# A change to a kernel

A Trainium2 kernel in raw Bass. Each change is traced through the code before it is run; then its result is given, and at the end why.

## The inputs

From the reference program:

~~~python
kernel_name = 'mk_xattn_seq_d1_seqx_r2_e184a8'
~~~

The reference program's inputs, by name, type and shape:

~~~text
x: float32 [2, 2048, 640]
ctx_2048: float32 [2, 154, 1024]
L0_xattn_Wq: float32 [640, 640]
L0_xattn_Wk: float32 [640, 1024]
L0_xattn_Wv: float32 [640, 1024]
L0_xattn_Wk_ip: float32 [640, 1024]
L0_xattn_Wv_ip: float32 [640, 1024]
L0_xattn_Wo: float32 [640, 640]
L0_xattn_bo: float32 [640]
~~~

## The kernel

This version passes the check below.

~~~python
from contextlib import ExitStack
import numpy as np
import concourse.bass as bass
from concourse import mybir
ACT = mybir.ActivationFunctionType
ALU = mybir.AluOpType
AXIS = mybir.AxisListType
F32 = mybir.dt.float32
F32R = mybir.dt.float32r
P = 128
BATCHES, SEQ, C, CTX_C = 2, 2048, 640, 1024
HEADS, KEYS, BRANCHES = 20, 77, 2
D = C // HEADS
SCALE = float(np.float32(1.0) / np.sqrt(np.float32(D)))
GROUP = P // D
GROUPS = C // P
CTX_CHUNKS = CTX_C // P
N = 256
SUB = N // P
TILES = BATCHES * SEQ // N
STEPS = TILES // BATCHES
UNITS = TILES * GROUPS
BLK = BRANCHES * KEYS
SHIFT_ROW = 3 * D
STACK = SHIFT_ROW + BRANCHES
PASSES = 3
STEPS_OF_PRODUCT = PASSES * GROUPS
MAX_ITEMS = GROUP + 1
SPREAD_LAG = 5
OUT_LAG = 10
HALF = D // 2
WARM_UP = 7
PIECES = [(0, 1), (1, 2), (2, 4), (4, 6), (6, 8)]
DMA = 16
class Unit:
    def __init__(self, t, c):
        carry, c = divmod(c, GROUPS * BATCHES)
        self.t, self.c = t + carry, c
        self.batch, self.g = divmod(c, GROUPS)
        self.slot = c % 2
        self.fixed = isinstance(self.t, int)
    def plus(self, k):
        return Unit(self.t, self.c + k)
    def tile_plus(self, k):
        return Unit(self.t, self.c - self.g + k * GROUPS)
    def number(self, scale=1, plus=0):
        return self.t * (GROUPS * BATCHES * scale) + (self.c * scale + plus)
    def tile(self, scale=1, plus=0):
        return self.t * (BATCHES * scale) + (self.batch * scale + plus)
    def uses_of_slot(self, scale=1):
        return self.t * (GROUPS * BATCHES // 2 * scale) + (self.c // 2 + 1) * scale
    def exists(self):
        return not self.fixed or 0 <= self.t < STEPS
def wait(eng, sem, value):
    if not isinstance(value, int) or value > 0:
        eng.wait_ge(sem, value)
def build(nc, x_d, ctx_d, wq_d, wk_d, wv_d, wo_d, bo_d, out_d):
    with ExitStack() as stack:
        def sbuf(name, shape, dt=F32, scope=stack):
            return scope.enter_context(nc.sbuf_tensor(name, shape, dt))
        def psum(name):
            return stack.enter_context(nc.psum_tensor(name, [P, 512], F32))
        def sem(name):
            return stack.enter_context(nc.semaphore(name))
        wq_hi = sbuf("wq_hi", [P, GROUPS, C], F32R)
        wo_hi = sbuf("wo_hi", [P, GROUPS, C], F32R)
        with ExitStack() as raw:
            wq_raw = sbuf("wq_raw", [P, GROUPS, C], scope=raw)
            wo_raw = sbuf("wo_raw", [P, GROUPS, C], scope=raw)
        wq_lo = sbuf("wq_lo", [P, GROUPS, C], F32R)
        wo_lo = sbuf("wo_lo", [P, GROUPS, C], F32R)
        k_stack = sbuf("k_stack", [P, BRANCHES, HEADS, BATCHES, KEYS], F32R)
        k_heads = sbuf("k_heads", [P, GROUPS, BATCHES, BRANCHES, KEYS], F32R)
        v = sbuf("v", [P, BRANCHES, BATCHES, C])
        bo = sbuf("bo", [P, GROUPS])
        ident = sbuf("ident", [P, P])
        sum_first = sbuf("sum_first", [P, D])
        sum_one = sbuf("sum_one", [P, 2 * D])
        low_rows = sbuf("low_rows", [P, 1])
        spread = sbuf("spread", [P, GROUPS, GROUP, D], F32R)
        x_raw = sbuf("x_raw", [P, GROUPS, N])
        x_hi = sbuf("x_hi", [P, BATCHES, GROUPS, N], F32R)
        x_lo = sbuf("x_lo", [P, BATCHES, GROUPS, N], F32R)
        q_hi = sbuf("q_hi", [P, 2, N], F32R)
        q_stack = sbuf("q_stack", [P, 2, GROUP, N], F32R)
        row_max = sbuf("row_max", [P, 2, BRANCHES, GROUP, SUB])
        max_rows = sbuf("max_rows", [BRANCHES * SUB * GROUP, 2, P], F32R)
        with ExitStack() as before:
            stage = [sbuf(f"stage{i}", [P, CTX_CHUNKS * C], scope=before) for i in range(BRANCHES)]
            ctx = sbuf("ctx", [P, BRANCHES, CTX_CHUNKS, BATCHES, KEYS], scope=before)
        probs = sbuf("probs", [P, GROUP, BRANCHES * N])
        scaled = sbuf("scaled", [P, 2, BRANCHES * N])
        attn_hi = sbuf("attn_hi", [P, BATCHES, GROUPS, N], F32R)
        pv_sb = sbuf("pv_sb", [P, GROUPS, BRANCHES * N])
        attn_lo = sbuf("attn_lo", [P, BATCHES, GROUPS, N], F32R)
        res = sbuf("res", [P, GROUPS, N])
        inv = sbuf("inv", [P, BRANCHES * N])
        inv_parts = sbuf("inv_parts", [P, BRANCHES * N], F32R)
        y = sbuf("y", [P, 2, N])
        v_chan = [stage[0][:, (GROUP + 2) * BRANCHES * N + br * GROUPS * BATCHES * KEYS:][:, 0:GROUPS * BATCHES * KEYS]
                  .rearrange("p (g n) -> p g n", g=GROUPS) for br in range(BRANCHES)]
        q_ps = psum("q_ps")
        x_ps = psum("x_ps")
        a_ps = [psum("a_ps0"), psum("a_ps1")]
        b_ps = [psum("b_ps0"), psum("b_ps1")]
        pv_ps = psum("pv_ps")
        sum_ps = psum("sum_ps")
        x_loaded = sem("x_loaded")
        wq_loaded, wo_loaded = sem("wq_loaded"), sem("wo_loaded")
        bo_loaded = sem("bo_loaded")
        ctx_loaded = [[sem(f"ctx_loaded{br}_{n}") for n in range(len(PIECES))] for br in range(BRANCHES)]
        wk_loaded = [[sem(f"wk_loaded{br}_{n}") for n in range(len(PIECES))] for br in range(BRANCHES)]
        wv_loaded = [[sem(f"wv_loaded{br}_{n}") for n in range(len(PIECES))] for br in range(BRANCHES)]
        wq_hi_done, wq_lo_done = sem("wq_hi_done"), sem("wq_lo_done")
        wo_hi_done, wo_lo_done = sem("wo_hi_done"), sem("wo_lo_done")
        consts = sem("consts")
        low_rows_done = sem("low_rows_done")
        shift_done = sem("shift_done")
        rows_picked = sem("rows_picked")
        k_acc = sem("k_acc")
        k_hi_done = sem("k_hi_done")
        k_lo_done = sem("k_lo_done")
        k_copied = [sem(f"k_copied{n}") for n in range(2)]
        v_acc = sem("v_acc")
        v_kept = [sem(f"v_kept{n}") for n in range(2)]
        v_turned = sem("v_turned")
        v_done = [sem(f"v_done{n}") for n in range(2)]
        v_zeroed = sem("v_zeroed")
        probs_zeroed = sem("probs_zeroed")
        x_hi_done, x_lo_done = sem("x_hi_done"), sem("x_lo_done")
        q_acc = sem("q_acc")
        q_hi_done = sem("q_hi_done")
        q_top_done = sem("q_top_done")
        q_low_done = sem("q_low_done")
        q_third = [sem(f"q_third{s}") for s in range(2)]
        max_ready, max_turned_over = sem("max_ready"), sem("max_turned_over")
        first_max_ready = sem("first_max_ready")
        max_read = sem("max_read")
        max_in = [sem(f"max_in{s}") for s in range(2)]
        b_ready, b_drained = sem("b_ready"), sem("b_drained")
        pv_ready = sem("pv_ready")
        pv_drained = sem("pv_drained")
        inv_done = sem("inv_done")
        sums_ready = sem("sums_ready")
        inv_spread = sem("inv_spread")
        out_ready = sem("out_ready")
        scaled_done = sem("scaled_done")
        y_done = sem("y_done")
        y_added = sem("y_added")
        last_added = sem("last_added")
        attn_done = sem("attn_done")
        attn_hi_done, attn_lo_done = sem("attn_hi_done"), sem("attn_lo_done")
        res_loaded = [sem(f"res_loaded{m}") for m in range(GROUPS)]
        stored = sem("stored")
        INV_STEPS = BRANCHES + 2
        K_ITEMS = BRANCHES * GROUPS
        max_banks = [*b_ps, *a_ps]
        k_banks = [a_ps, b_ps]
        v_banks = [[pv_ps, sum_ps], b_ps]
        turn_banks = [x_ps, pv_ps, sum_ps]
        def group_cols(g):
            return slice(g // 2 * BATCHES * KEYS, (g // 2 + 1) * BATCHES * KEYS)
        LAST = Unit(STEPS - 1, GROUPS)
        last_out = [x_ps, pv_ps, x_ps, pv_ps, x_ps, *a_ps, *b_ps, q_ps]
        LAST_CHUNKS = [LAST.plus(m) for m in range(-GROUPS, GROUPS)]
        def last_place(c):
            return x_raw[:, c.g, :] if c.number() >= LAST.number() else res[:, c.g, :]
        block = stack.enter_context(nc.Block())
        def stages(emit):
            def pair(t):
                for c in range(GROUPS * BATCHES):
                    emit(Unit(t, c))
            pair(0)
            with emit.engine.Fori(1, STEPS - 1) as t:
                pair(t)
            pair(STEPS - 1)
        @block.sync
        def _(sp):
            def pieces(weights, br, loaded, parts=range(len(PIECES)), with_ctx=False):
                w = stage[br][:].rearrange("p (k c) -> p k c", k=CTX_CHUNKS)
                for n in parts:
                    first, end = PIECES[n]
                    if with_ctx:
                        sp.dma_start(ctx[:, br, first:end], ctx_d[:, br, first:end]).then_inc(ctx_loaded[br][n], DMA)
                    sp.dma_start(w[:, first:end], weights[br, :, first:end]).then_inc(loaded[br][n], DMA)
            pieces(wk_d, 0, wk_loaded, with_ctx=True)
            pieces(wk_d, 1, wk_loaded, with_ctx=True)
            sp.wait_ge(k_acc, 1)
            pieces(wv_d, 0, wv_loaded, range(3))
            sp.dma_start(wq_raw[:], wq_d).then_inc(wq_loaded, DMA)
            pieces(wv_d, 0, wv_loaded, range(3, 4))
            sp.dma_start(x_raw[:], x_d[0, 0]).then_inc(x_loaded, DMA)
            pieces(wv_d, 0, wv_loaded, range(4, len(PIECES)))
            sp.dma_start(bo[:], bo_d).then_inc(bo_loaded, DMA)
            sp.wait_ge(k_acc, 2)
            pieces(wv_d, 1, wv_loaded)
            sp.dma_start(wo_raw[:], wo_d).then_inc(wo_loaded, DMA)
            sp.wait_ge(x_lo_done, 1)
            sp.dma_start(x_raw[:], x_d[0, 1]).then_inc(x_loaded, DMA)
            def maxima(u):
                wait(sp, max_read, u.number(MAX_ITEMS, MAX_ITEMS))
                sp.dma_start(q_stack[SHIFT_ROW:STACK, u.slot].bitcast(F32),
                             max_rows[:, u.slot, :].bitcast(F32)).then_inc(max_in[u.slot], DMA)
            def store(c):
                wait(sp, y_added, c.number(1, 1))
                sp.dma_start(out_d[c.t, c.batch, :, c.g, :], res[:, c.g, :]).then_inc(stored, DMA)
            def load_residual(c):
                wait(sp, stored, c.number(DMA, (1 - GROUPS) * DMA))
                if c.fixed and c.number() == 0:
                    sp.wait_ge(v_acc, BRANCHES)
                sp.dma_start(res[:, c.g, :], x_d[c.t, c.batch, :, c.g, :]).then_inc(res_loaded[c.g], DMA)
            def third_block(u):
                wait(sp, q_top_done, u.number(1, 1))
                sp.dma_start(q_stack[2 * D:3 * D, u.slot].bitcast(F32),
                             q_stack[0:D, u.slot].bitcast(F32)).then_inc(q_third[u.slot], DMA)
            def emit(u):
                ahead = u.tile_plus(2)
                if u.plus(1).exists():
                    maxima(u.plus(1))
                if u.plus(2).exists():
                    third_block(u.plus(2))
                if u.plus(-OUT_LAG).exists():
                    store(u.plus(-OUT_LAG))
                if u.plus(GROUPS - OUT_LAG).exists():
                    load_residual(u.plus(GROUPS - OUT_LAG))
                if u.g == 2 and ahead.exists():
                    wait(sp, x_lo_done, u.tile(1, 2))
                    sp.dma_start(x_raw[:], x_d[ahead.t, ahead.batch]).then_inc(x_loaded, DMA)
            third_block(Unit(0, 0))
            maxima(Unit(0, 0))
            third_block(Unit(0, 1))
            emit.engine = sp
            stages(emit)
            for n, c in enumerate(LAST_CHUNKS):
                sp.wait_ge(last_added, n + 1)
                sp.dma_start(out_d[c.t, c.batch, :, c.g, :], last_place(c)).then_inc(stored, DMA)
            sp.wait_ge(stored, TILES * GROUPS * DMA)
        @block.gpsimd
        def _(pool):
            nc.gpsimd.memset(ident[:], 0.0).then_inc(consts, 1)
            pool.wait_ge(consts, 1)
            nc.gpsimd.affine_select(out=ident[:], in_=ident[:], compare_op=ALU.not_equal, fill=1.0, base=0,
                                    pattern=[[-1, P]], channel_multiplier=1).then_inc(consts, 1)
            nc.gpsimd.memset(sum_one[:], 0.0).then_inc(consts, 1)
            nc.gpsimd.memset(sum_first[:], 1.0).then_inc(consts, 1)
            pool.wait_ge(consts, 4)
            nc.gpsimd.memset(sum_one[:, D - 1:2 * D:HALF], 1.0).then_inc(consts, 1)
            for c in (0, HALF):
                nc.gpsimd.memset(sum_first[:, c + 1:c + GROUPS], 0.0).then_inc(consts, 1)
            nc.gpsimd.memset(spread[:].bitcast(F32), 0.0).then_inc(consts, 1)
            for step, row in enumerate((0, HALF)):
                pool.wait_ge(consts, 8 + step)
                nc.gpsimd.affine_select(out=spread[:], in_=spread[:], compare_op=ALU.not_equal, fill=1.0, base=-row,
                                        pattern=[[-1, GROUPS], [-D, GROUP], [0, D]],
                                        channel_multiplier=1).then_inc(consts, 1)
            def split_x(u):
                wait(pool, x_hi_done, u.tile(1, 1))
                nc.gpsimd.tensor_tensor(x_lo[:, u.batch], x_raw[:], x_hi[:, u.batch].bitcast(F32),
                                        ALU.subtract).then_inc(x_lo_done, 1)
            def add_branches(u):
                wait(pool, scaled_done, u.number(1, 1))
                s = u.slot
                nc.gpsimd.tensor_tensor(scaled[:, s, 0:N], scaled[:, s, 0:N], scaled[:, s, N:2 * N],
                                        ALU.add).then_inc(attn_done, 1)
            def attn_low(u):
                wait(pool, attn_hi_done, u.number(1, 1))
                nc.gpsimd.tensor_tensor(attn_lo[:, u.batch, u.g, :], scaled[:, u.slot, 0:N],
                                        attn_hi[:, u.batch, u.g, :].bitcast(F32), ALU.subtract).then_inc(attn_lo_done, 1)
            def add_residual(c):
                wait(pool, y_done, c.number(1, 1))
                wait(pool, res_loaded[c.g], c.tile(DMA, DMA))
                nc.gpsimd.tensor_tensor(res[:, c.g, :], y[:, c.slot, :], res[:, c.g, :], ALU.add).then_inc(y_added, 1)
            def emit(u):
                ahead, norm, chunk = u.tile_plus(1), u.plus(-SPREAD_LAG), u.plus(-OUT_LAG)
                if norm.plus(-1).exists():
                    if u.g == 1:
                        add_branches(norm.plus(-1))
                    attn_low(norm.plus(-1))
                if norm.exists() and u.g != 0:
                    add_branches(norm)
                if u.g == 1 and ahead.exists() and not (u.fixed and u.number() == 1):
                    split_x(ahead)
                if chunk.exists():
                    add_residual(chunk)
            split_x(Unit(0, 0))
            split_x(Unit(0, GROUPS))
            emit.engine = pool
            stages(emit)
            attn_low(LAST.plus(-1))
            add_branches(LAST)
            for g in range(GROUPS):
                if g + 1 < GROUPS:
                    add_branches(LAST.plus(g + 1))
                attn_low(LAST.plus(g))
        @block.scalar
        def _(act):
            def q_high(u):
                wait(act, q_acc, u.number(1, 1))
                wait(act, max_ready, u.number(1, -1))
                wait(act, q_low_done, u.number(1, -1))
                nc.scalar.activation(q_hi[:, u.slot, :], q_ps[:, 0:N], ACT.Copy).then_inc(q_hi_done, 1)
            def q_top(u):
                wait(act, b_ready, u.number(GROUP, -GROUP))
                wait(act, q_hi_done, u.number(1, 1))
                for j in range(GROUP):
                    done = nc.scalar.activation(q_stack[0:D, u.slot, j, :],
                                                q_hi[j * D:(j + 1) * D, u.slot, :].bitcast(F32), ACT.Copy)
                done.then_inc(q_top_done, 1)
            def exp(u, j):
                wait(act, b_ready, u.number(GROUP, j + 1))
                if j == 0:
                    wait(act, pv_ready, u.number())
                nc.scalar.activation(probs[0:KEYS, j, :], b_ps[j % 2][0:KEYS, :], ACT.Exp).then_inc(b_drained, 1)
            def keep_pv(u):
                wait(act, pv_ready, u.number(1, 1))
                wait(act, scaled_done, u.number(1, 1 - SPREAD_LAG))
                nc.scalar.activation(pv_sb[:, u.g, :], pv_ps[:], ACT.Copy).then_inc(pv_drained, 1)
            def split_x(u):
                wait(act, x_loaded, u.tile(DMA, DMA))
                wait(act, q_acc, u.number(1, -GROUPS))
                nc.scalar.activation(x_hi[:, u.batch], x_raw[:], ACT.Copy).then_inc(x_hi_done, 1)
            def add_bias(c):
                wait(act, out_ready, c.number(1, 1))
                nc.scalar.activation(y[:, c.slot, :], x_ps[:, 0:N], ACT.Identity, bias=bo[:, c.g:c.g + 1]).then_inc(y_done, 1)
            def attn_high(u):
                wait(act, attn_done, u.number(1, 1))
                nc.scalar.activation(attn_hi[:, u.batch, u.g, :], scaled[:, u.slot, 0:N], ACT.Copy).then_inc(attn_hi_done, 1)
            def emit(u):
                ahead, nxt = u.tile_plus(2), u.plus(2)
                norm, chunk = u.plus(-1 - SPREAD_LAG), u.plus(-OUT_LAG)
                exp(u, 0)
                exp(u, 1)
                if u.plus(-1).exists():
                    keep_pv(u.plus(-1))
                exp(u, 2)
                if norm.exists() and u.g != 1:
                    attn_high(norm)
                exp(u, 3)
                if nxt.exists():
                    q_high(nxt)
                    q_top(nxt)
                if norm.exists() and u.g == 1:
                    attn_high(norm)
                if chunk.exists():
                    add_bias(chunk)
                if u.g == GROUPS - 1 and ahead.exists():
                    split_x(ahead)
                if u.fixed and u.number() == 0:
                    split_x(Unit(0, GROUPS))
                if u.fixed and u.number() in range(GROUPS):
                    weight_high(wo_hi[:, u.g], wo_raw[:, u.g], wo_loaded, wo_hi_done)
            def weight_high(hi, raw, loaded, done):
                act.wait_ge(loaded, DMA)
                nc.scalar.activation(hi, raw, ACT.Copy).then_inc(done, 1)
            def keys_high(item):
                br, g = divmod(item, GROUPS)
                act.wait_ge(k_acc, br + 1)
                if g >= 2:
                    act.wait_ge(k_lo_done, item - 1)
                nc.scalar.activation(k_heads[:, g, :, br, :],
                                     k_banks[br][g % 2][:, group_cols(g)].rearrange("p (b n) -> p b n", b=BATCHES),
                                     ACT.Copy, scale=SCALE).then_inc(k_hi_done, 1)
            def keys_top(item):
                br, g = divmod(item, GROUPS)
                act.wait_ge(k_hi_done, item + 1)
                for j in range(GROUP):
                    nc.scalar.activation(k_stack[0:D, br, g * GROUP + j],
                                         k_heads[j * D:(j + 1) * D, g, :, br, :].bitcast(F32),
                                         ACT.Copy).then_inc(k_copied[0], 1)
            def keep_v(br):
                act.wait_ge(v_acc, br + 1)
                nc.scalar.activation(v_chan[br][:, 0::2],
                                     v_banks[br][0][:, 0:3 * BATCHES * KEYS].rearrange("p (g n) -> p g n", g=3),
                                     ACT.Copy).then_inc(v_kept[0], 1)
            def place_v(item):
                br, g = divmod(item, GROUPS)
                act.wait_ge(v_turned, item + 1)
                nc.scalar.activation(v[0:KEYS, br, :, g * P:(g + 1) * P],
                                     turn_banks[item % 3][0:KEYS, 0:BATCHES * P].rearrange("p (b c) -> p b c", b=BATCHES),
                                     ACT.Copy).then_inc(v_done[0], 1)
            act.wait_ge(consts, 2)
            act.wait_ge(shift_done, 1)
            for br in range(BRANCHES):
                nc.scalar.activation(k_stack[SHIFT_ROW:STACK, br], k_stack[SHIFT_ROW:STACK, br].bitcast(F32), ACT.Copy,
                                     scale=ident[SHIFT_ROW:STACK, SHIFT_ROW + br:SHIFT_ROW + br + 1]).then_inc(rows_picked, 1)
            text_items, ip_items = range(GROUPS), range(GROUPS, K_ITEMS)
            for item in text_items:
                keys_high(item)
            for item in text_items:
                keys_top(item)
            for item in ip_items:
                keys_high(item)
            weight_high(wq_hi[:], wq_raw[:], wq_loaded, wq_hi_done)
            split_x(Unit(0, 0))
            for item in ip_items:
                keys_top(item)
            keep_v(0)
            q_high(Unit(0, 0))
            q_top(Unit(0, 0))
            act.wait_ge(v_zeroed, 1)
            for item in range(0, GROUPS, 2):
                place_v(item)
            keep_v(1)
            q_high(Unit(0, 1))
            for item in range(GROUPS + 1, K_ITEMS, 2):
                place_v(item)
            q_top(Unit(0, 1))
            act.wait_ge(probs_zeroed, 1)
            act.wait_ge(bo_loaded, DMA)
            emit.engine = act
            stages(emit)
            keep_pv(LAST.plus(GROUPS - 1))
            for g in range(-1, GROUPS):
                attn_high(LAST.plus(g))
        @block.vector
        def _(dve):
            nc.vector.memset(k_stack[SHIFT_ROW:STACK].bitcast(F32), -1.0).then_inc(shift_done, 1)
            nc.vector.memset(v[64:P], 0.0).then_inc(v_zeroed, 1)
            dve.wait_ge(consts, 2)
            nc.vector.tensor_reduce(low_rows[:], ident[:].rearrange("p (j d) -> p j d", j=GROUP)[:, :, HALF:], AXIS.XY,
                                    ALU.add, negate=True).then_inc(low_rows_done, 1)
            def weight_low(hi, raw, lo, hi_done, count, done):
                dve.wait_ge(hi_done, count)
                nc.vector.tensor_tensor(lo, raw, hi.bitcast(F32), ALU.subtract).then_inc(done, 1)
            def q_low(u):
                wait(dve, q_hi_done, u.number(1, 1))
                wait(dve, b_ready, u.number(GROUP, -GROUP))
                for j in range(GROUP):
                    rows = slice(j * D, (j + 1) * D)
                    done = nc.vector.tensor_tensor(q_stack[D:2 * D, u.slot, j, :], q_ps[rows, 0:N],
                                                   q_hi[rows, u.slot, :].bitcast(F32), ALU.subtract)
                done.then_inc(q_low_done, 1)
            def max_piece(u, j, bank):
                if not (u.fixed and u.number() == 0):
                    wait(dve, max_ready, u.number(1, 1))
                nc.vector.tensor_reduce(row_max[:, u.slot, :, j, :].rearrange("p r s -> p s r"),
                                        bank[:, 0:SUB * BLK].rearrange("p (s r n) -> p s r n", s=SUB, r=BRANCHES),
                                        AXIS.X, ALU.max).then_inc(max_read, 1)
            def max_turned(u):
                wait(dve, max_turned_over, u.number(1, 1))
                wait(dve, max_in[u.slot], u.uses_of_slot(DMA) - DMA)
                nc.vector.tensor_copy(max_rows[:, u.slot, :],
                                      a_ps[0][0:BRANCHES * SUB * GROUP, 0:P]).then_inc(max_read, 1)
            def invert_branch(u, br):
                wait(dve, sums_ready, u.tile(1, 1))
                half = slice(br * N, (br + 1) * N)
                nc.vector.reciprocal(inv[:, half], sum_ps[:, half]).then_inc(inv_done, 1)
            def split_inverse(u):
                wait(dve, inv_spread, u.number())
                wait(dve, inv_done, u.tile(INV_STEPS, BRANCHES))
                nc.vector.tensor_copy(inv_parts[:], inv[:]).then_inc(inv_done, 1)
                wait(dve, inv_done, u.tile(INV_STEPS, BRANCHES + 1))
                nc.vector.scalar_tensor_tensor(out=inv_parts[:], in0=inv_parts[:].bitcast(F32), scalar=low_rows[:],
                                               in1=inv[:], op0=ALU.mult, op1=ALU.add).then_inc(inv_done, 1)
            def normalise(u, bank=a_ps[1]):
                wait(dve, inv_spread, u.number(1, 1))
                wait(dve, pv_drained, u.number(1, 1))
                wait(dve, attn_lo_done, u.number(1, -1))
                nc.vector.tensor_tensor(scaled[:, u.slot, :], bank[:], pv_sb[:, u.g, :],
                                        ALU.mult).then_inc(scaled_done, 1)
            def finish_last(n):
                c = LAST_CHUNKS[n]
                dve.wait_ge(out_ready, c.number(1, 1))
                if c.number() < LAST.number():
                    dve.wait_ge(res_loaded[c.g], c.tile(DMA, DMA))
                nc.vector.scalar_tensor_tensor(out=last_place(c), in0=last_out[n][:, 0:N], scalar=bo[:, c.g:c.g + 1],
                                               in1=last_place(c), op0=ALU.add, op1=ALU.add).then_inc(last_added, 1)
            def emit(u):
                norm, nxt, ahead, before = u.plus(-SPREAD_LAG), u.plus(1), u.plus(2), u.tile_plus(-1)
                inverting = u.g == 0 and before.exists()
                if inverting:
                    invert_branch(before, 0)
                if nxt.exists():
                    max_turned(nxt)
                if inverting:
                    invert_branch(before, 1)
                if u.g == 1 and norm.exists():
                    normalise(norm.plus(-1))
                if u.g != 0 and norm.exists():
                    normalise(norm)
                if ahead.exists():
                    q_low(ahead)
                    for j in (0, 1):
                        max_piece(ahead, j, max_banks[j])
                if inverting:
                    split_inverse(before)
                if ahead.exists():
                    for j in (2, 3):
                        max_piece(ahead, j, max_banks[j])
                if u.fixed and u.number() in range(GROUPS):
                    weight_low(wo_hi[:, u.g], wo_raw[:, u.g], wo_lo[:, u.g], wo_hi_done, u.g + 1, wo_lo_done)
            def keys_low(item):
                br, g = divmod(item, GROUPS)
                dve.wait_ge(k_hi_done, item + 1)
                for j in range(GROUP):
                    rows = slice(j * D, (j + 1) * D)
                    done = nc.vector.scalar_tensor_tensor(
                        out=k_stack[2 * D:3 * D, br, g * GROUP + j],
                        in0=k_banks[br][g % 2][rows, group_cols(g)].rearrange("p (b n) -> p b n", b=BATCHES),
                        scalar=SCALE, in1=k_heads[rows, g, :, br, :].bitcast(F32), op0=ALU.mult, op1=ALU.subtract)
                done.then_inc(k_lo_done, 1)
            def keys_second(item):
                br, g = divmod(item, GROUPS)
                for j in range(GROUP):
                    nc.vector.tensor_copy(k_stack[D:2 * D, br, g * GROUP + j],
                                          k_heads[j * D:(j + 1) * D, g, :, br, :].bitcast(F32)).then_inc(k_copied[1], 1)
            def keep_v(br):
                dve.wait_ge(v_acc, br + 1)
                nc.vector.tensor_copy(v_chan[br][:, 1::2],
                                      v_banks[br][1][:, 0:2 * BATCHES * KEYS].rearrange("p (g n) -> p g n", g=2)
                                      ).then_inc(v_kept[1], 1)
            def place_v(item):
                br, g = divmod(item, GROUPS)
                dve.wait_ge(v_turned, item + 1)
                nc.vector.tensor_copy(v[0:KEYS, br, :, g * P:(g + 1) * P],
                                      turn_banks[item % 3][0:KEYS, 0:BATCHES * P].rearrange("p (b c) -> p b c", b=BATCHES)
                                      ).then_inc(v_done[1], 1)
            text_items, ip_items = range(GROUPS), range(GROUPS, K_ITEMS)
            for item in text_items:
                keys_low(item)
            for item in text_items:
                keys_second(item)
            for item in ip_items:
                keys_low(item)
            weight_low(wq_hi[:], wq_raw[:], wq_lo[:], wq_hi_done, 1, wq_lo_done)
            for item in ip_items:
                keys_second(item)
            keep_v(0)
            q_low(Unit(0, 0))
            nc.vector.memset(probs[64:P], 0.0).then_inc(probs_zeroed, 1)
            for j in range(GROUP):
                dve.wait_ge(first_max_ready, j // 2 + 1)
                max_piece(Unit(0, 0), j, a_ps[j % 2])
            dve.wait_ge(v_zeroed, 1)
            max_turned(Unit(0, 0))
            for item in range(1, GROUPS, 2):
                place_v(item)
            keep_v(1)
            place_v(GROUPS)
            q_low(Unit(0, 1))
            for item in range(GROUPS + 2, K_ITEMS, 2):
                place_v(item)
            for j in range(GROUP):
                max_piece(Unit(0, 1), j, max_banks[j])
            dve.wait_ge(bo_loaded, DMA)
            dve.wait_ge(low_rows_done, 1)
            emit.engine = dve
            stages(emit)
            for br in range(BRANCHES):
                invert_branch(LAST, br)
            split_inverse(LAST)
            finish_last(0)
            normalise(LAST, sum_ps)
            for n in (1, 2):
                finish_last(n)
            for g in (1, 2, 3):
                normalise(LAST.plus(g), sum_ps)
                if g + 2 < GROUPS:
                    finish_last(g + 2)
            normalise(LAST.plus(4), sum_ps)
            for n in range(GROUPS, 2 * GROUPS):
                finish_last(n)
        @block.tensor
        def _(pe):
            LAST_CHUNK = PASSES * (GROUPS - 1)
            def product_step(n, out, hi, lo, moving_hi, moving_lo):
                kind, k = divmod(n, GROUPS - 1) if n < LAST_CHUNK else (n - LAST_CHUNK, GROUPS - 1)
                return nc.tensor.matmul(out, (lo if kind == 1 else hi)(k), (moving_lo if kind == 2 else moving_hi)(k),
                                        start=(n == 0), stop=(n == STEPS_OF_PRODUCT - 1), skip_group_check=True)
            def project_q(u, first=0, end=STEPS_OF_PRODUCT):
                if not u.exists():
                    return
                cols = slice(u.g * P, (u.g + 1) * P)
                if first == 0:
                    if u.g == 0:
                        wait(pe, x_lo_done, u.tile(1, 1))
                    wait(pe, q_low_done, u.number())
                for n in range(first, end):
                    done = product_step(n, q_ps[:, 0:N], lambda k: wq_hi[:, k, cols], lambda k: wq_lo[:, k, cols],
                                        lambda k: x_hi[:, u.batch, k, :], lambda k: x_lo[:, u.batch, k, :])
                if end == STEPS_OF_PRODUCT:
                    done.then_inc(q_acc, 1)
            def max_matmuls(u, heads, banks):
                for sub in range(SUB):
                    for j, bank in zip(heads, banks):
                        rows = slice(j * D, (j + 1) * D)
                        done = nc.tensor.matmul(bank[:, sub * BLK:(sub + 1) * BLK],
                                                q_hi[rows, u.slot, sub * P:(sub + 1) * P],
                                                k_heads[rows, u.g, u.batch].rearrange("p r n -> p (r n)"),
                                                start=True, stop=True, skip_group_check=True)
                return done
            def max_scores(u):
                wait(pe, q_hi_done, u.number(1, 1))
                wait(pe, max_read, u.number(MAX_ITEMS))
                wait(pe, scaled_done, u.number(1, -1 - SPREAD_LAG - (u.plus(-2).g == 0)))
                wait(pe, b_drained, u.number(GROUP, -GROUP))
                max_matmuls(u, range(GROUP), max_banks).then_inc(max_ready, 1)
            def turn_maxima(u):
                wait(pe, max_read, u.number(MAX_ITEMS, GROUP))
                nc.tensor.transpose(a_ps[0][0:BRANCHES * SUB * GROUP, 0:P],
                                    row_max[:, u.slot].rearrange("p r j s -> p (r j s)"), ident[:]
                                    ).then_inc(max_turned_over, 1)
            def scores(u, j):
                if j == 0:
                    wait(pe, q_third[u.slot], u.uses_of_slot(DMA))
                    wait(pe, max_in[u.slot], u.uses_of_slot(DMA))
                if u.plus(1).exists():
                    if j < 2:
                        wait(pe, max_read, u.number(MAX_ITEMS, MAX_ITEMS + j + 1))
                elif j == 0:
                    wait(pe, q_low_done, u.number(1, 1))
                if j >= 2 or not u.plus(1).exists():
                    wait(pe, b_drained, u.number(GROUP, j - 1))
                for br in range(BRANCHES):
                    done = nc.tensor.matmul(b_ps[j % 2][0:KEYS, br * N:(br + 1) * N],
                                            k_stack[0:STACK, br, u.g * GROUP + j, u.batch, :],
                                            q_stack[0:STACK, u.slot, j, :], start=True, stop=True)
                done.then_inc(b_ready, 1)
            def row_sums(u):
                if not u.plus(2).exists():
                    wait(pe, b_drained, u.number(GROUP, GROUP))
                if u.g == 0:
                    wait(pe, inv_done, u.tile(INV_STEPS, BRANCHES - INV_STEPS))
                if u.fixed and u.number() == 0:
                    for n in range(2):
                        pe.wait_ge(v_done[n], K_ITEMS // 2)
                first, last = u.g == 0, u.g == GROUPS - 1
                for j in range(GROUP):
                    done = nc.tensor.matmul(sum_ps[j * D:(j + 1) * D, :],
                                            sum_first[:] if first else sum_one[:, D - 1 - u.g:2 * D - 1 - u.g],
                                            probs[:, j, :], start=first, stop=last, skip_group_check=True)
                if last:
                    done.then_inc(sums_ready, 1)
            def weigh_values(u):
                wait(pe, pv_drained, u.number())
                for br in range(BRANCHES):
                    for j in range(GROUP):
                        h = u.g * GROUP + j
                        done = nc.tensor.matmul(pv_ps[j * D:(j + 1) * D, br * N:(br + 1) * N],
                                                v[:, br, u.batch, h * D:(h + 1) * D],
                                                probs[:, j, br * N:(br + 1) * N], start=True, stop=True)
                done.then_inc(pv_ready, 1)
            def spread_matmuls(u, bank):
                sel = spread[:, u.g].rearrange("p j d -> p (j d)")
                nc.tensor.matmul(bank[:], sel, inv_parts[:], start=True, stop=True).then_inc(inv_spread, 1)
            def spread_inverse(u):
                if u.g == 0:
                    wait(pe, inv_done, u.tile(INV_STEPS, INV_STEPS))
                if u.g == 1 or not u.plus(SPREAD_LAG + 1).exists():
                    wait(pe, scaled_done, u.number())
                spread_matmuls(u, a_ps[1])
            def project_out(c):
                wait(pe, y_done, c.number())
                out_chunk(c, x_ps)
            def out_chunk(c, bank):
                cols = slice(c.g * P, (c.g + 1) * P)
                for n in range(STEPS_OF_PRODUCT):
                    if c.g == 0 and n == 0:
                        wait(pe, attn_hi_done, c.number(1, GROUPS - 1))
                    if c.g == 0 and n == 2 * (GROUPS - 1):
                        wait(pe, attn_lo_done, c.number(1, GROUPS - 1))
                    if c.g == 0 and n == LAST_CHUNK:
                        wait(pe, attn_hi_done, c.number(1, GROUPS))
                    if c.g == 0 and n == STEPS_OF_PRODUCT - 1:
                        wait(pe, attn_lo_done, c.number(1, GROUPS))
                    done = product_step(n, bank[:, 0:N], lambda k: wo_hi[:, k, cols], lambda k: wo_lo[:, k, cols],
                                        lambda k: attn_hi[:, c.batch, k, :], lambda k: attn_lo[:, c.batch, k, :])
                done.then_inc(out_ready, 1)
            def end_last_tiles():
                def spread_last(g):
                    if g == 0:
                        pe.wait_ge(inv_done, LAST.tile(INV_STEPS, INV_STEPS))
                    else:
                        pe.wait_ge(scaled_done, LAST.number(1, g))
                    spread_matmuls(LAST.plus(g), sum_ps)
                def grow(k):
                    pe.wait_ge(attn_hi_done, LAST.number(1, k + 1))
                    chunks = [(bank[:, 0:N], slice(m * P, (m + 1) * P)) for m, bank in enumerate(last_out[GROUPS:])]
                    for out, cols in chunks:
                        for w in (wo_hi, wo_lo):
                            nc.tensor.matmul(out, w[:, k, cols], attn_hi[:, LAST.batch, k, :],
                                             start=(k == 0 and w is wo_hi), stop=False, skip_group_check=True)
                    pe.wait_ge(attn_lo_done, LAST.number(1, k + 1))
                    for out, cols in chunks:
                        done = nc.tensor.matmul(out, wo_hi[:, k, cols], attn_lo[:, LAST.batch, k, :], start=False,
                                                stop=(k == GROUPS - 1), skip_group_check=True)
                        if k == GROUPS - 1:
                            done.then_inc(out_ready, 1)
                def chunk(n):
                    if n == 0:
                        pe.wait_ge(y_done, LAST.number(1, -GROUPS))
                    elif n == 1:
                        pe.wait_ge(pv_drained, UNITS)
                    else:
                        pe.wait_ge(last_added, n - 1)
                    out_chunk(LAST_CHUNKS[n], last_out[n])
                chunk(0)
                chunk(1)
                spread_last(0)
                chunk(2)
                spread_last(1)
                chunk(3)
                spread_last(2)
                grow(0)
                chunk(4)
                spread_last(3)
                grow(1)
                spread_last(4)
                for k in range(2, GROUPS):
                    grow(k)
            def emit(u):
                nxt, norm, chunk = u.plus(1), u.plus(-SPREAD_LAG), u.plus(-OUT_LAG)
                scores(u, 0)
                project_q(u.plus(2), 0, 3)
                scores(u, 1)
                project_q(u.plus(2), 3, 7)
                if nxt.exists():
                    turn_maxima(nxt)
                if u.g == 1 and norm.exists():
                    spread_inverse(norm.plus(-1))
                scores(u, 2)
                project_q(u.plus(2), 7, 11)
                scores(u, 3)
                project_q(u.plus(2), 11)
                if u.g != 0 and norm.exists():
                    spread_inverse(norm)
                if chunk.exists():
                    project_out(chunk)
                if u.plus(2).exists():
                    max_scores(u.plus(2))
                row_sums(u)
                weigh_values(u)
                if u.fixed and u.number() == OUT_LAG - 1:
                    pe.wait_ge(wo_lo_done, GROUPS)
            def project_ctx(banks, weights_loaded, br, chunks, done_sem):
                w = stage[br][:].rearrange("p (k c) -> p k c", k=CTX_CHUNKS)
                for k in chunks:
                    for n, (first, _) in enumerate(PIECES):
                        if k == first:
                            pe.wait_ge(ctx_loaded[br][n], DMA)
                            pe.wait_ge(weights_loaded[br][n], DMA)
                    for g in range(GROUPS):
                        done = nc.tensor.matmul(banks[g % 2][:, group_cols(g)], w[:, k, g * P:(g + 1) * P],
                                                ctx[:, br, k].rearrange("p b n -> p (b n)"), start=(k == 0 and g < 2),
                                                stop=(k == CTX_CHUNKS - 1), skip_group_check=True)
                    if k == CTX_CHUNKS - 1:
                        done.then_inc(done_sem, 1)
            def turn_v(item):
                br, g = divmod(item, GROUPS)
                pe.wait_ge(v_kept[g % 2], br + 1)
                if item >= 3:
                    pe.wait_ge(v_done[(item - 3) % 2], (item - 3) // 2 + 1)
                for b in range(BATCHES):
                    done = nc.tensor.transpose(turn_banks[item % 3][0:KEYS, b * P:(b + 1) * P],
                                               v_chan[br][:, g, b * KEYS:(b + 1) * KEYS], ident[:])
                done.then_inc(v_turned, 1)
            pe.wait_ge(consts, 2)
            for _ in range(WARM_UP):
                nc.tensor.matmul(x_ps[:, 0:P], ident[:], ident[:], start=True, stop=True)
            for br in range(BRANCHES):
                project_ctx(k_banks[br], wk_loaded, br, range(CTX_CHUNKS), k_acc)
            project_ctx(v_banks[0], wv_loaded, 0, range(CTX_CHUNKS), v_acc)
            pe.wait_ge(k_lo_done, K_ITEMS)
            pe.wait_ge(consts, 10)
            first = Unit(0, 0)
            def project_ip_values(first_chunk, end):
                project_ctx(v_banks[1], wv_loaded, 1, range(first_chunk, end), v_acc)
            project_ip_values(0, 1)
            pe.wait_ge(wq_lo_done, 1)
            project_q(first)
            project_ip_values(1, 4)
            wait(pe, q_hi_done, 1)
            max_matmuls(first, (0, 1), a_ps).then_inc(first_max_ready, 1)
            project_ip_values(4, 5)
            wait(pe, max_read, 2)
            max_matmuls(first, (2, 3), a_ps).then_inc(first_max_ready, 1)
            project_ip_values(5, 6)
            turn_maxima(first)
            turn_v(0)
            turn_v(1)
            project_ip_values(6, 7)
            for item in range(2, GROUPS):
                turn_v(item)
            project_ip_values(7, CTX_CHUNKS)
            project_q(first.plus(1))
            for item in range(GROUPS, K_ITEMS):
                turn_v(item)
            pe.wait_ge(max_read, MAX_ITEMS)
            wait(pe, q_hi_done, 2)
            max_matmuls(first.plus(1), range(GROUP), max_banks).then_inc(max_ready, 2)
            for n in range(2):
                pe.wait_ge(k_copied[n], K_ITEMS * GROUP)
            pe.wait_ge(rows_picked, BRANCHES)
            emit.engine = pe
            stages(emit)
            end_last_tiles()
def kernel(x, ctx_2048, L0_xattn_Wq, L0_xattn_Wk, L0_xattn_Wv, L0_xattn_Wk_ip, L0_xattn_Wv_ip, L0_xattn_Wo, L0_xattn_bo):
    import concourse.bacc as bacc
    from concourse.bass_utils import run_bass_kernel_spmd
    def chunked(w):
        w = np.asarray(w)
        return np.ascontiguousarray(w.T.reshape(w.shape[1] // P, P, w.shape[0]).transpose(1, 0, 2))
    x = np.asarray(x)
    ctx = np.asarray(ctx_2048)
    arrays = {
        "x_in": np.ascontiguousarray(x.reshape(BATCHES, STEPS, N, GROUPS, P).transpose(1, 0, 4, 3, 2)),
        "ctx_in": np.ascontiguousarray(ctx.reshape(BATCHES, BRANCHES, KEYS, CTX_CHUNKS, P).transpose(4, 1, 3, 0, 2)),
        "wq_in": chunked(L0_xattn_Wq),
        "wk_in": np.stack([chunked(L0_xattn_Wk), chunked(L0_xattn_Wk_ip)]),
        "wv_in": np.stack([chunked(L0_xattn_Wv), chunked(L0_xattn_Wv_ip)]),
        "wo_in": chunked(L0_xattn_Wo),
        "bo_in": np.ascontiguousarray(np.asarray(L0_xattn_bo).reshape(GROUPS, P).T),
    }
    nc = bacc.Bacc("TRN2", target_bir_lowering=False, num_devices=1)
    args = [nc.dram_tensor(name, a.shape, mybir.dt.from_np(a.dtype), kind="ExternalInput").ap()
            for name, a in arrays.items()]
    out = nc.dram_tensor("y_out", (STEPS, BATCHES, P, GROUPS, N), F32, kind="ExternalOutput").ap()
    build(nc, *args, out)
    y = run_bass_kernel_spmd(nc, [arrays], core_ids=[0]).results[0]["y_out"]
    return np.ascontiguousarray(y.transpose(1, 0, 4, 3, 2)).reshape(BATCHES, SEQ, C)
~~~

## The check

Each version is built for the chip and then run in the instruction-level simulator with its race detector on. The run must end, and the outputs must be finite and agree with the reference within bounds. A version can fail by a data race, a semaphore race, a deadlock, NaN or inf, wrong values, a read of memory that it has not written, or a refusal by the build. The simulator fills memory that was never written with NaN and refuses most reads of bytes that still belong to an earlier tile.

## Change 1, to the kernel above

~~~diff
--- before.py
+++ after.py
@@ -28,6 +28,7 @@
 MAX_ITEMS = GROUP + 1
 SPREAD_LAG = 5
 OUT_LAG = 10
+STORE_LAG = 11
 HALF = D // 2
 WARM_UP = 7
 PIECES = [(0, 1), (1, 2), (2, 4), (4, 6), (6, 8)]
@@ -166,12 +167,13 @@
         def last_place(c):
             return x_raw[:, c.g, :] if c.number() >= LAST.number() else res[:, c.g, :]
         block = stack.enter_context(nc.Block())
-        def stages(emit):
+        def stages(emit, peeled=1):
             def pair(t):
                 for c in range(GROUPS * BATCHES):
                     emit(Unit(t, c))
-            pair(0)
-            with emit.engine.Fori(1, STEPS - 1) as t:
+            for t in range(peeled):
+                pair(t)
+            with emit.engine.Fori(peeled, STEPS - 1) as t:
                 pair(t)
             pair(STEPS - 1)
         @block.sync
@@ -201,9 +203,10 @@
                 wait(sp, max_read, u.number(MAX_ITEMS, MAX_ITEMS))
                 sp.dma_start(q_stack[SHIFT_ROW:STACK, u.slot].bitcast(F32),
                              max_rows[:, u.slot, :].bitcast(F32)).then_inc(max_in[u.slot], DMA)
+            out_tiles = out_d.rearrange("s b p g n -> (s b) p g n")
             def store(c):
                 wait(sp, y_added, c.number(1, 1))
-                sp.dma_start(out_d[c.t, c.batch, :, c.g, :], res[:, c.g, :]).then_inc(stored, DMA)
+                sp.dma_start(out_tiles[c.tile(), :, c.g, :], res[:, c.g, :]).then_inc(stored, DMA)
             def load_residual(c):
                 wait(sp, stored, c.number(DMA, (1 - GROUPS) * DMA))
                 if c.fixed and c.number() == 0:
@@ -217,20 +220,23 @@
                 ahead = u.tile_plus(2)
                 if u.plus(1).exists():
                     maxima(u.plus(1))
-                if u.plus(2).exists():
-                    third_block(u.plus(2))
-                if u.plus(-OUT_LAG).exists():
-                    store(u.plus(-OUT_LAG))
-                if u.plus(GROUPS - OUT_LAG).exists():
-                    load_residual(u.plus(GROUPS - OUT_LAG))
+                if u.plus(GROUPS - STORE_LAG - 1).exists():
+                    load_residual(u.plus(GROUPS - STORE_LAG - 1))
+                if u.plus(-STORE_LAG).exists():
+                    store(u.plus(-STORE_LAG))
                 if u.g == 2 and ahead.exists():
                     wait(sp, x_lo_done, u.tile(1, 2))
                     sp.dma_start(x_raw[:], x_d[ahead.t, ahead.batch]).then_inc(x_loaded, DMA)
+                if u.plus(2).exists():
+                    third_block(u.plus(2))
             third_block(Unit(0, 0))
             maxima(Unit(0, 0))
             third_block(Unit(0, 1))
             emit.engine = sp
-            stages(emit)
+            stages(emit, 2)
+            load_residual(LAST.plus(-2))
+            store(LAST.plus(GROUPS - STORE_LAG))
+            load_residual(LAST.plus(-1))
             for n, c in enumerate(LAST_CHUNKS):
                 sp.wait_ge(last_added, n + 1)
                 sp.dma_start(out_d[c.t, c.batch, :, c.g, :], last_place(c)).then_inc(stored, DMA)
@@ -649,12 +655,13 @@
                 if u.g == 1 or not u.plus(SPREAD_LAG + 1).exists():
                     wait(pe, scaled_done, u.number())
                 spread_matmuls(u, a_ps[1])
-            def project_out(c):
-                wait(pe, y_done, c.number())
-                out_chunk(c, x_ps)
-            def out_chunk(c, bank):
+            def project_out(c, first=0, end=STEPS_OF_PRODUCT):
+                if first == 0:
+                    wait(pe, y_done, c.number())
+                out_chunk(c, x_ps, first, end)
+            def out_chunk(c, bank, first=0, end=STEPS_OF_PRODUCT):
                 cols = slice(c.g * P, (c.g + 1) * P)
-                for n in range(STEPS_OF_PRODUCT):
+                for n in range(first, end):
                     if c.g == 0 and n == 0:
                         wait(pe, attn_hi_done, c.number(1, GROUPS - 1))
                     if c.g == 0 and n == 2 * (GROUPS - 1):
@@ -665,7 +672,8 @@
                         wait(pe, attn_lo_done, c.number(1, GROUPS))
                     done = product_step(n, bank[:, 0:N], lambda k: wo_hi[:, k, cols], lambda k: wo_lo[:, k, cols],
                                         lambda k: attn_hi[:, c.batch, k, :], lambda k: attn_lo[:, c.batch, k, :])
-                done.then_inc(out_ready, 1)
+                if end == STEPS_OF_PRODUCT:
+                    done.then_inc(out_ready, 1)
             def end_last_tiles():
                 def spread_last(g):
                     if g == 0:
@@ -722,10 +730,14 @@
                 project_q(u.plus(2), 7, 11)
                 scores(u, 3)
                 project_q(u.plus(2), 11)
-                if u.g != 0 and norm.exists():
+                if u.g > 1 and norm.exists():
                     spread_inverse(norm)
                 if chunk.exists():
-                    project_out(chunk)
+                    project_out(chunk, 0, 6)
+                if u.g == 1 and norm.exists():
+                    spread_inverse(norm)
+                if chunk.exists():
+                    project_out(chunk, 6)
                 if u.plus(2).exists():
                     max_scores(u.plus(2))
                 row_sums(u)
~~~

### Trace

1. The diff, hunk by hunk.
- `STORE_LAG = 11` is a new constant. OUT_LAG stays 10.
- `stages(emit, peeled=1)` unrolls `peeled` pairs, then runs `Fori(peeled, STEPS - 1)`. Only sync passes 2.
- `out_tiles` is a merged view of `out_d`, and `store` indexes it with `c.tile()`.
- Sync's `emit`: order becomes maxima, `load_residual(u-7)`, `store(u-11)`, x load, `third_block(u+2)`. Touches `res`, `stored`, `res_loaded`, `x_raw`, `q_stack`, `q_third`.
- Sync's tail: two residual loads and one store after `stages`.
- PE: `project_out` and `out_chunk` gain `first` and `end`, with `out_ready` only at the end. Touches `x_ps`.
- PE's `emit`: at g == 1 `spread_inverse(norm)` (bank `a_ps[1]`) falls between steps 0..5 and 6..14 of the output product.

2. Constants: TILES 16, STEPS 8, ten units per pair, 80 units, LAST number 75.

3. Peeling. Does the symbolic loop ever name a unit below 0, since `exists()` is always true there? At t=2, c=0, `u.plus(-11)` gives divmod(-11, 10) = (-2, 9), so t becomes 0, number 9. With one pair peeled it would have been -1, so the second peel is needed. At fixed t=1, c=0 it gives t=-1, which `0 <= self.t < STEPS` drops; at c=1 it gives unit 0. For the load, -7 gives carry -1 at most. At t=6, `plus(2)` reaches t=7 and `tile_plus(2)` reaches t=7, both valid. Sync thus runs units 0..19, 20..69, 70..79, the same 80 as the other engines.

4. The store's index. `c.tile()` is `self.t * 2 + self.batch`. `(s b)` merges adjacent outer dims of a contiguous tensor of shape (8, 2, P, 5, 256), so row 2s+b equals `[s, b]`. In the loop t-2 or t-1 times 2 plus batch stays within 0..11. The same affine form over the loop variable already serves in `number` for waits, and an affine index into DRAM is the kind `x_d[ahead.t, ...]` uses. Each unit writes its own rows.

5. Which stores and loads occur? Loop stores are u-11 for u=11..79: chunks 0..68. The tail has `store(LAST.plus(5-11))` = 69. LAST_CHUNKS covers 70..79. Total 80, which meets `stored >= TILES * GROUPS * DMA`. Loads are u-7 for u=7..79: chunks 0..72, then 73 and 74 in the tail. That is every chunk below 75; chunks 75..79 use `x_raw` in `last_place`. No count is off.

6. Is the wait on `stored` ambiguous? The Trainium skill's DMA page warns that DMAs in flight which share one semaphore can fill a count for one another. `load_residual(c)` waits for 16(c-4), that is, all of stores 0..c-5. At unit u, c=u-7, and the last store issued before it is u-12 = c-5, from the previous unit. Issued count equals waited count: at u=20, c=13, wait 144 = 9 stores, 0..8, and store 8 was issued at u=19. Had the store stayed ahead of the load, ten would be out. In the tail, load 73 waits for 69 stores (0..68 issued), then store 69, then load 74 waits for 70. Every wait demands the full sum of what is outstanding.

7. `res` hazards. Load c overwrites chunk c-5 after its store has landed. `add_residual(c)` waits `res_loaded[c.g] >= 16(tile+1)`, and `store(c)` waits `y_added >= c+1`. The next load on that semaphore, c+5, follows store c, so `res_loaded` holds at most one DMA in flight. The first load, now at u=7, still waits `v_acc >= BRANCHES` before it overwrites staged memory; negative targets for c<4 are skipped by `value > 0`.

8. Can the later residual load starve the pool? `add_residual(c)` is at pool unit c+10; load c is at sync unit c+7 and needs store c-5 from sync unit c+6, which needs `add_residual(c-5)` at pool unit c+5. All strictly earlier. At the end, `finish_last(4)` needs load 74, hence store 69, hence `add_residual(69)` at pool unit 79, hence out chunk 69 on PE at unit 79, ahead of `end_last_tiles`. No cycle.

9. `third_block(u+2)` now sits behind the store and the x load; does that close a ring? Its consumer is `scores(u+2, 0)`. Store u-11 needs `add_residual(u-11)` at pool unit u-1, `add_bias` at scalar unit u-1 and PE unit u-1. The x load at g == 2 waits `x_lo_done >= tile+2`, given by the pool's split at its unit u-1; just before, `attn_low(u-7)` needs `attn_high(u-7)`, in scalar unit u-1 after `q_top(u+1)`. That asks PE for `project_q(u+1)` and b_ready through u-1, both in PE unit u-1. PE unit u-1 needs `q_third` only for u-1, issued at sync unit u-3, and `max_in` for u-1, issued at u-2. For u=2 the count of 2 comes from the two splits before the loop. The ring stays open by three units.

10. `q_third` and slot reuse. `third_block(u+2)` waits `q_top_done >= u+3`; `q_top(u+2)` waits b_ready of 4(u+1), so scores of u have read the slot, and they waited for the previous third DMA. The moved DMA writes rows 64..95 only, apart from the shift rows of `maxima`. Safe.

11. The split product on PE. For g == 0 chunks the waits at n = 0, 8, 12, 14 are reached: 0 in the first part, the rest in the second. `start` belongs to n=0, `stop` to n=14, and `out_ready` is incremented once by the second part's last matmul. Between them, at g == 1, a start matmul hits `a_ps[1]`. The PSUM page confines the clear to the written bank and quadrants, so `x_ps` keeps its bits. `skip_group_check=True` stands on the product steps. `x_ps` has no reader until `out_ready`, and the next chunk waits `y_done`.

12. The moved spread. Units 6 and 11: at u=6 norm=1 exists and chunk does not, so the spread is still issued; at u=11 chunk=1, and steps 0..5 precede it. g > 1 keeps the earlier place; g == 0 has none. It waits `scaled_done >= norm.number()`, so the previous contents of `a_ps[1]` were read. `max_scores(u+2)` still comes after it and waits for scaled through u-5 = norm. Maxima of u+1 in that bank were consumed before `turn_maxima(u+1)` passed.

13. New order cycle? The spread now stands behind `y_done >= u-10`, from `add_bias(u-11)` at scalar unit u-1. That depends on `q_high(u+1)` and `attn_high(u-7)`; the latter needs the spread of u-7, issued at PE unit u-2. Neither needs the spread of u-5. DVE's `normalise(norm)` waits longer, but PE needs nothing that DVE does after it before the spread: `q_low(u+1)` was DVE unit u-1. This closes too.

14. Weighing: no fault found. The riskiest access is the residual load over `res` before its old store has landed, closed by `wait(sp, stored, c.number(DMA, (1 - GROUPS) * DMA))` with exactly those stores issued. The remaining doubt is the builder's handling of the merged index. The forecast is a pass.

Verdict before the run: it passes the check (chance of passing: 90 in 100).

### Result

The version passed the check. It also gave the right result on a Trainium2 chip.

## Why change 1 passed

A near version failed with a semaphore race:

~~~text
SemaphoreRace: SP (I-161) waits for semaphore $189 stored >= 16, which can be met by SP (I-152) (incremented it to 16) and also by SP (I-159) (incremented it to 32): on hardware the wait may pass after either.
~~~

From that version to this one:

~~~diff
--- before.py
+++ after.py
@@ -221,8 +221,8 @@
                 if u.plus(1).exists():
                     maxima(u.plus(1))
+                if u.plus(GROUPS - STORE_LAG - 1).exists():
+                    load_residual(u.plus(GROUPS - STORE_LAG - 1))
                 if u.plus(-STORE_LAG).exists():
                     store(u.plus(-STORE_LAG))
-                if u.plus(GROUPS - STORE_LAG - 1).exists():
-                    load_residual(u.plus(GROUPS - STORE_LAG - 1))
                 if u.g == 2 and ahead.exists():
                     wait(sp, x_lo_done, u.tile(1, 2))
~~~

The easiest place to break was `wait(sp, stored, c.number(DMA, (1 - GROUPS) * DMA))`, because every store adds to the single semaphore `stored`. In `emit`, `load_residual(u.plus(GROUPS - STORE_LAG - 1))` takes chunk u-7 and waits for 16(u-11), the sum of stores 0..u-12. With the load ahead of `store(u.plus(-STORE_LAG))`, exactly those stores have been issued, so only their full completion can meet the wait.

The near version differs in that order alone. Its first positive wait falls at unit 12: chunk 5, target 16. Store 0 went out at unit 11, and store 1 has just gone out. That fits the message: `stored >= 16` can be met by the increment to 16 and also by the one to 32. Mapping I-152 and I-159 to stores 0 and 1 is likely, since the message names no chunk. On the chip the near version was not run.

The rule comes from the message, and the Trainium skill's DMA page agrees: with two DMAs in flight on one semaphore, the later one's early increments can fill the count.

The kernel before the change kept the equality another way: store u-10 first, then load u-5, with a target of u-9 stores and u-9 issued. The tail keeps it too: load 73 needs 69 stores, store 69 follows, then load 74 needs 70.

The trace in hindsight. The forecast was right, and step 6 decided it: it compared stores issued with stores waited for, and its "ten would be out" for the other order is exactly the near version's fault. Step 9 has a false detail: "just before, `attn_low(u-7)`". At pool unit u-1, `add_branches(norm)` for unit u-6 stands between that call and `split_x(ahead)`. It needs the spread of u-6, the very one moved in PE unit u-1. That spread waits behind `y_done` >= u-11, given by `add_bias(u-12)` in scalar unit u-2, so the ring still stays open and the conclusion stands. The pass settles the doubt left in step 14, the builder's handling of the merged index `out_tiles[c.tile(), :, c.g, :]`.

To carry over. When a lag or the order of DMAs sharing one completion semaphore changes, recount at each wait how many have been issued against how many the target sums; an extra one issued before the wait, and not ordered after the increments that the wait counts, lets it pass for the wrong DMA.
